# A change to a kernel

A Trainium2 kernel in Tile. Each change is traced through the code before it is run; then its result is given, and at the end why.

## The inputs

From the reference program:

~~~python
kernel_name = 'mk_gnn_resnorm_d1_gnn_r8_2b60a8'
~~~

The reference program's inputs, by name, type and shape:

~~~text
x: float32 [1250, 512]
src: int32 [40000]
dst: int32 [40000]
edge_attr_3: float32 [40000, 3]
edge_weight: float32 [40000]
L0_gnn_W1: float32 [128, 128]
L0_gnn_b1: float32 [128]
L0_gnn_W2: float32 [20, 384]
L0_gnn_b2: float32 [384]
L0_gnn_W3: float32 [128, 384]
L0_gnn_b3: float32 [384]
L0_gnn_U: float32 [128, 128]
L0_gnn_V: float32 [128, 128]
L0_gnn_Wu1: float32 [256, 128]
L0_gnn_bu1: float32 [128]
L0_gnn_Wu2: float32 [128, 384]
L0_gnn_bu2: float32 [384]
~~~

## The kernel

This version passes the check below. Parts that the changes do not touch are left out, as marked.

~~~python
import itertools
import math
from contextlib import ExitStack
import numpy as np
import concourse.bass as bass
import concourse.tile as tile
from concourse import mybir
from concourse._compat import with_exitstack
F32 = mybir.dt.float32
F16 = mybir.dt.float16
BF16 = mybir.dt.bfloat16
F32R = mybir.dt.float32r
I32 = mybir.dt.int32
AF = mybir.ActivationFunctionType
ALU = mybir.AluOpType
AX = mybir.AxisListType
PSUM = bass.MemoryType.PSUM
P = 128
C = 128
V = 3 * C
R_CUT = 1.4415
N_RBF = 20
EPS = 1e-05
MAGIC = 12582912.0
TWO_PI = float(np.nextafter(np.float32(2.0 * math.pi), np.float32(0.0)))
NORM = 0.5 * math.sqrt(2.0 / R_CUT)
FEAT = 32
BIAS_ROWS = 65
CARRY = 4
CHUNK = 512
TPC = CHUNK // P
# ... lines 32 to 37 stand in the diff
KEPT = P - 2 * MARGIN
LOW = 256
PARTS = 5
PACK = 4096.0
REC = 8
GROUP = 4
LEAD = 3
LAG = 2
def by_component(ap):
    return ap.rearrange("p (k c) -> p k c", k=3)
class Shared:
    pass
@with_exitstack
def gnn_resnorm(
    ctx: ExitStack,
    tc: tile.TileContext,
    x: bass.AP,
    src: bass.AP,
    dst: bass.AP,
    edge_attr: bass.AP,
    edge_weight: bass.AP,
    w1: bass.AP,
    b1: bass.AP,
    w2: bass.AP,
    b2: bass.AP,
    w3: bass.AP,
# ... lines 64 to 71 left out
):
    nc = tc.nc
    n_nodes, width = x.shape
    n_edges = src.shape[0]
    NB = -(-n_nodes // P)
    tail = n_nodes - (NB - 1) * P
    NCH = -(-n_edges // CHUNK)
    NGR = -(-NCH // CPG)
    NCP = NGR * CPG
    sh = Shared()
    sh.x, sh.src, sh.dst, sh.edge_attr, sh.edge_weight, sh.out = (
        x, src, dst, edge_attr, edge_weight, out,
    )
    sh.n_nodes, sh.width, sh.n_edges, sh.NB, sh.tail = n_nodes, width, n_edges, NB, tail
    sh.NCH, sh.NGR, sh.NCP = NCH, NGR, NCP
    const = ctx.enter_context(tc.tile_pool(name="const", bufs=1))
    fields = ctx.enter_context(tc.tile_pool(name="fields", bufs=1))
    sh.counts = fields.tile([P, NB, NGR * GSPAN + REACH - GSPAN], F16, name="counts")
    edges = sh.counts.rearrange("s a n -> s (a n)")[:NCP, : 10 * CHUNK].bitcast(F32)
    sh.att_r, sh.src_r, sh.wgt_r = (
        edges[:, a * CHUNK : (a + n) * CHUNK] for a, n in ((0, 3), (3, 1), (4, 1))
    )
# ... lines 94 to 97 left out
    full = n_edges // CHUNK
    rest = n_edges - full * CHUNK
    def load_edges(t, ap, per=1):
        flat = ap if per == 1 else ap.rearrange("e k -> (e k)")
        n = full * CHUNK * per
        nc.sync.dma_start(t[:full, :], flat[:n].rearrange("(c e) -> c e", e=CHUNK * per))
        if rest:
            nc.sync.dma_start(
                t[full : full + 1, : rest * per], flat[n:].rearrange("(o e) -> o e", o=1)
# ... lines 107 to 109 left out
    unfilled = full // 32 * 32
    nc.vector.memset(sh.att_r[unfilled:, :], 0.0)
    def numbers(shape, pattern, base, step, name):
        t = const.tile(shape, F32, name=name)
        nc.gpsimd.iota(
            t, pattern=pattern, base=base, channel_multiplier=step,
# ... lines 116 to 119 left out
    assert all(0 <= inside - (SHARE * c - MARGIN) < WIN for c in range(full, NCP))
# ... lines 121 to 123 left out
    first_last = slice(0, 3, 2)
    three = bias_f.rearrange("(r q) f -> r q f", q=32)[:, 0, :]
    nc.sync.dma_start(three[:, :V], b3.rearrange("(o f) -> o f", o=1).to_broadcast([3, V]))
    for h in range(2):
        nc.sync.dma_start(
            three[:, V + h * C : V + (h + 1) * C],
            bu2.rearrange("(h o c) -> h o c", o=1, c=C)[2 * h].to_broadcast([3, C]),
        )
    sh.nodes = const.tile([P, NB * width], F32, name="nodes")
    sh.xt = sh.nodes.rearrange("p (b f) -> p b f", f=width)
    size = CPG * (V + 2 * C)
    sh.more = const.tile([P, 3 * size], F32, name="more")
    sh.rooms = [
        t[:, k * size : (k + 1) * size].rearrange("p (t f) -> p t f", t=CPG)
        for t, n in ((sh.more, 3), (sh.nodes, 2)) for k in range(n)
    ]
    last = n_nodes + MARGIN - (NB - 1) * P
    warm = const.tile([P, 1], F32, name="warm")
    nc.vector.memset(warm, 0.0)
    nc.vector.memset(sh.xt[last // 32 * 32 :, NB - 1, :], 0.0)
# ... lines 144 to 149 left out
    load_all_nodes(nc.scalar, slice(V, width))
# ... lines 151 to 158 left out
    load_all_nodes(nc.gpsimd, slice(0, V))
    def load(engine, ap, shape, name):
        t = const.tile(shape, F32, name=name)
        engine.dma_start(t, ap)
        return t
    sh.h_t = const.tile([C, NB * P], F32, name="h_t")
    sh.w1_sb = load(nc.sync, w1, [C, C], "w1_sb")
    sh.b1_sb = load(nc.sync, b1.rearrange("(p o) -> p o", o=1), [C, 1], "b1_sb")
    sh.w3_sb = load(nc.sync, w3, [C, V], "w3_sb")
# ... lines 168 to 170 left out
    w2_sb = const.tile([P, V + CARRY], F32)
    nc.vector.memset(w2_sb, 0.0)
    for i in range(GROUP):
        nc.gpsimd.dma_start(w2_sb[i * FEAT : i * FEAT + N_RBF, :V], w2)
        nc.gpsimd.dma_start(
            w2_sb[i * FEAT + N_RBF : i * FEAT + N_RBF + 1, :V], b2.rearrange("(o f) -> o f", o=1)
        )
    sh.w2_sb = w2_sb
    sh.u_sb = load(nc.gpsimd, u, [C, C], "u_sb")
    sh.v_sb = load(nc.gpsimd, v, [C, C], "v_sb")
    sh.wu1_sb = load(nc.gpsimd, wu1.rearrange("(h p) f -> p h f", p=C), [C, 2, C], "wu1_sb")
    sh.bu1_sb = load(nc.gpsimd, bu1.rearrange("(p o) -> p o", o=1), [C, 1], "bu1_sb")
    sh.wu2_sb = load(
        nc.gpsimd, wu2.rearrange("p (h c) -> p h c", c=C)[:, first_last, :], [C, 2, C], "wu2_sb"
    )
    sh.b3, sh.bu2 = b3, bu2
# ... lines 187 to 194 left out
    sh.ones_r = const.tile([BIAS_ROWS, P], BF16, name="ones_r")
    nc.vector.tensor_copy(sh.ones_r, ones[:BIAS_ROWS, :])
    nc.vector.tensor_scalar(half_n, half_n, 0.5, None, op0=ALU.mult)
    sh.ones, sh.ident, sh.lane, sh.part, sh.half_n = ones, ident, lane, part, half_n
    row_i = front.tile([P, 1], I32)
    nc.vector.tensor_copy(row_i, part)
    nc.vector.tensor_scalar(row_i, row_i, -WIN, None, op0=ALU.bitwise_and)
# ... lines 202 to 207 left out
    nc.vector.tensor_scalar(w2_sb[:, V:], lane[:, :CARRY], own, None, op0=ALU.is_equal)
    nc.vector.scalar_tensor_tensor(
        place[:, 0:1], place[:, 2:3], float(SHARE - WIN) / WIN, part, op0=ALU.mult, op1=ALU.add
# ... lines 211 to 217 left out
    sh.sel = const.tile([P, 2, P], F32, name="sel")
# ... lines 219 to 226 left out
    nc.vector.tensor_scalar(ends[:, 1:2], ends[:, 1:2], float(WIN - 1), None, op0=ALU.is_gt)
# ... lines 228 to 234 left out
    sh.carried = fields.tile([P, NGR, TPC * CPG, CARRY], F32, name="carried")
    sh.attr, sh.local = sh.carried[:, :, :, :3], sh.carried[:, :, :, 3]
    sh.weight = fields.tile([P, NGR, TPC * CPG], F32, name="weight")
    sh.src_i = fields.tile([P, NGR, TPC * CPG], I32, name="src_i")
    sh.src_f = fields.tile([P, NGR, TPC * CPG], F32, name="src_f")
    def by_tile(ps, t, col, per, to, bufs=2):
# ... lines 241 to 244 left out
        nc.scalar.copy(
            to.rearrange("p g (i j) -> p i g j", i=TPC),
            tp[:, :, :NCP].rearrange("p i (g j) -> p i g j", j=CPG),
# ... lines 248 to 253 left out
        s_t = front.tile([C, 4 * P], F32, name="s_t", bufs=3)
        nc.vector.tensor_copy(s_t[:, : n * P], tp[:, : n * P])
        s_ts.append(s_t)
    def inner_layer(s_t, b0, n):
        hp = ps_front.tile([C, 4 * P], F32, name="pp", bufs=4)
        nc.tensor.matmul(hp[:, : n * P], sh.w1_sb, s_t[:, : n * P], start=True, stop=True)
        nc.scalar.activation(
            sh.h_t[:, b0 * P : (b0 + n) * P], hp[:, : n * P], AF.Silu, bias=sh.b1_sb
        )
    sh.by_tile = by_tile
    by_tile(ps_front, local_r, 0, 1, sh.local, 1)
    sh.table1 = tc.dram_tile([NB * P, V + 2 * C], F32, name="table1")
    sh.table2 = tc.dram_tile([NB * P, width], F32, name="table2")
    def make_rows(b0, n):
        row = sh.rooms[b0 // 4]
        for b in range(b0, b0 + n):
            pp = ps_front.tile([P, 4 * P], F32, name="pp", bufs=4)[:, :V]
            nc.tensor.matmul(pp, sh.ones_r, sh.bias[:, :V], start=True, stop=False)
            nc.tensor.matmul(
                pp, sh.h_t[:, b * P : (b + 1) * P], sh.w3_sb, start=False, stop=True
            )
            table_row(nc, sh, pp, b, row[:, b - b0, :])
    def make_sources(step):
        if step == 0:
            nc.vector.tensor_scalar(
                sh.src_r, sh.src_r.bitcast(I32), float(MARGIN), None, op0=ALU.add
# ... lines 280 to 285 stand in the diff
        turn_s(*span)
    inner_layer(s_ts[0], *spans[0])
    sh.bias = const.tile([BIAS_ROWS, V + 2 * C], BF16, name="bias")
    def split_bias(cols):
        left = bias_f[:BIAS_ROWS, cols]
        nc.vector.tensor_copy(sh.bias[:, cols], left)
        nc.vector.tensor_sub(left, left, sh.bias[:, cols])
        for row in range(32, BIAS_ROWS, 32):
            nc.vector.tensor_copy(sh.bias[row : row + 1, cols], bias_f[row : row + 1, cols])
        low_row = slice(BIAS_ROWS - 1, BIAS_ROWS)
        nc.vector.tensor_sub(
            sh.bias[low_row, cols], bias_f[low_row, cols], sh.bias[low_row, cols]
        )
    split_bias(slice(0, V))
    inner_layer(s_ts[1], *spans[1])
    turn_s(*spans[2])
    assert len(spans) == 3
    make_rows(*spans[0])
    make_sources(0)
    inner_layer(s_ts[2], *spans[2])
    make_rows(*spans[1])
    make_sources(1)
    make_rows(*spans[2])
    split_bias(slice(V, V + 2 * C))
    front_scope.close()
    misses_v = nc.values_load(missed_i[0:1, 0:1], min_val=0, max_val=n_edges)
# ... lines 312 to 318 left out
def by_sixteen(n):
    whole = n // 16 * 16
    return [(first, end) for first, end in ((0, whole), (whole, n)) if end > first]
def load_nodes(engine, sh, to, first, end, cols, at=0):
    low, high, node = places(sh, first)
    if end > first + 1:
        n = P * (end - first)
        engine.dma_start(
            to[:, first - at : end - at, cols],
# ... lines 328 to 330 left out
    for i, j in by_sixteen(high - low):
        engine.dma_start(to[low + i : low + j, first - at, cols], sh.x[node + i : node + j, cols])
def turns(nc, rbf, r, half_n, n):
# ... lines 334 to 336 left out
    nc.vector.tensor_mul(
        turn[:, :, :N_RBF],
        ratio[:, :, None].to_broadcast([P, n, N_RBF]),
        half_n[:, None, :].to_broadcast([P, n, N_RBF]),
# ... lines 341 to 350 left out
def damp(nc, rbf, r, wave, basis, n):
# ... lines 352 to 357 left out
    nc.vector.tensor_mul(
        basis[:, :, :N_RBF],
        wave[:, :, :N_RBF],
        cut[:, :, None].to_broadcast([P, n, N_RBF]),
    )
def second_table(tc, sh):
    nc = tc.nc
    NB, width, x1, ident = sh.NB, sh.width, sh.x1, sh.ident
    with tc.tile_pool(name="upd1", bufs=1) as one, tc.tile_pool(
        name="upd2", bufs=1
    ) as two, tc.tile_pool(name="ps_upd", bufs=1, space=PSUM) as ps_upd:
# ... lines 369 to 403 left out
        for b in range(NB):
# ... lines 405 to 421 left out
            nc.vector.tensor_mul(
                row[:, :V].rearrange("p (c k) -> p c k", k=3),
                vu[:, b, :].rearrange("p (c k) -> p c k", k=3),
                s13[:, 0, :, None].to_broadcast([P, C, 3]),
# ... lines 426 to 449 left out
def first_table(tc, sh):
    nc = tc.nc
    NB = sh.NB
    with tc.tile_pool(name="node1", bufs=1) as one, tc.tile_pool(
        name="node2", bufs=2
    ) as two, tc.tile_pool(name="ps_node", bufs=2, space=PSUM) as ps_node:
        s_t = one.tile([C, NB * P], F32)
        h_t = one.tile([C, NB * P], F32)
        for b0 in range(0, NB, 4):
            n = min(4, NB - b0)
            cols = slice(b0 * P, (b0 + n) * P)
# ... lines 461 to 469 left out
            nc.tensor.matmul(pp, sh.ones_r, sh.bias[:, :V], start=True, stop=False)
            nc.tensor.matmul(pp, h_t[:, b * P : (b + 1) * P], sh.w3_sb, start=False, stop=True)
            table_row(nc, sh, pp, b, two.tile([P, V + 2 * C], F32, name="row"))
def table_row(nc, sh, pp, b, row):
    nc.scalar.copy(row[:, V:], pp[:, C:])
    nc.vector.tensor_mul(
        row[:, :V].rearrange("p (k c) -> p k c", k=3),
        sh.xt[:, b, :V].rearrange("p (c k) -> p k c", k=3),
        pp[:, None, :C].to_broadcast([P, 3, C]),
    )
    nc.sync.dma_start(sh.table1[b * P : (b + 1) * P, :], row)
def windowed(tc, sh):
    nc = tc.nc
    NB, NGR, NCH, width = sh.NB, sh.NGR, sh.NCH, sh.width
    lane, ident = sh.lane, sh.ident
    last_rows = sh.n_edges - (NCH - 1) * CHUNK
    NP = NB * P
    BANK = 512
    EPG = TPC * CPG
    CASTS = 2
    assert NP == PARTS * LOW and P == 2 * GSPAN and WIN == 2 * SHARE and NGR == 2 * NB
    assert NB * width == 2 * CPG * (V + 2 * C)
    assert LOW == 2 * P and PARTS * REACH <= BANK and sh.n_nodes + MARGIN <= NP
    def lanes(g, i, j):
        c = g * CPG + j
# ... lines 495 to 501 stand in the diff
        return [j for j in range(CPG) if lanes(g, i, j)]
    def runs(g, i):
        out = []
        for j in tiles(g, i):
            if out and lanes(g, i, out[-1][-1]) == lanes(g, i, j):
                out[-1].append(j)
# ... lines 508 to 513 stand in the diff
        return max(i for i in range(TPC) if lanes(g, i, j))
    resid = tc.dram_tile([NP, width], F32, name="resid")
    spilled = tc.dram_tile([(NB + 2) * P, width], F32, name="spilled")
    counts = sh.counts
    by_group = counts.rearrange("s (p h) n -> s h p n", h=2)
    with tc.tile_pool(name="msg", bufs=4) as pool, tc.tile_pool(
        name="rbf", bufs=1
    ) as rbf, tc.manual_schedule(), ExitStack() as banks:
        number = pool.tile([P, LOW], F16, name="number", bufs=1)
        nc.gpsimd.iota(
            number, pattern=[[1, LOW]], base=0, channel_multiplier=0,
            allow_small_or_imprecise_dtypes=True,
        )
        turn = pool.tile([P, 2, N_RBF, EPG], F32, name="turn", bufs=1)
        upper, lower = (
            pool.tile([P, NB, width], F32R, name=name, bufs=1) for name in ("upper", "lower")
        )
        NE = NGR * EPG
        every = sh.weight.rearrange("p g t -> p (g t)")
        inv = pool.tile([P, V], F32, name="vv", bufs=1)[:, :NE]
        ratio = pool.tile([P, NE], F32, name="ratio", bufs=1)
        quarter = pool.tile([P, 1], F32, name="quarter", bufs=1)
        eps = pool.tile([P, 1], F32, name="eps", bufs=1)
        fade = pool.tile([P, NE], F32, name="fade", bufs=1)
        src_f = sh.src_f.rearrange("p g t -> p (g t)")
        low = pool.tile([P, NE], F32, name="low", bufs=1)
# ... lines 540 to 561 left out
        def split_sources(step):
            if step == 0:
                floors(part, LOW)
                nc.vector.scalar_tensor_tensor(
                    column, part[:, :, None].to_broadcast([P, NE, 2]), float(WIN),
                    sh.local.rearrange("p g t -> p (g t)")[:, :, None].to_broadcast([P, NE, 2]),
# ... lines 568 to 581 left out
        sums = {1: pool.tile([P, width], F32, name="sums_1", bufs=2)}
        nc.gpsimd.memset(sums[1][P - WIN :, :], 0.0)
        def work():
            return ps_work.tile([P, BANK], F32, name="work")
        rows_of, msgs, onehots, turned, hots, spread = {}, {}, {}, {}, {}, {}
# ... lines 587 to 589 left out
        def gather(t, behind=None):
            g, i = batches[t]
            rows_t = next(rooms)
            for j in tiles(g, i):
                n = lanes(g, i, j)
                got = nc.gpsimd.indirect_dma_start(
                    out=rows_t[:n, j, :],
                    out_offset=None,
                    in_=sh.table1,
                    in_offset=bass.IndirectOffsetOnAxis(
                        ap=sh.src_i[:n, g, i * CPG + j : i * CPG + j + 1], axis=0
                    ),
                )
                if behind is not None and j == 0:
                    tc.add_manual_dep(
                        got.ins, behind.ins.name, sync,
                        reason="so that rows come while PE is ahead of DVE",
                    )
            rows_of[t] = rows_t
        def make_turns(g, n, part):
            shape = [P, n, N_RBF, EPG]
            args = turn[:, :n].rearrange("p g n t -> p (g n t)")
            if part == 0:
                share = ratio[:, g * EPG : (g + n) * EPG].rearrange("p (g t) -> p g t", t=EPG)
                nc.vector.tensor_mul(
                    turn[:, :n], share[:, :, None, :].to_broadcast(shape),
                    sh.half_n[:, None, :, None].to_broadcast(shape),
# ... lines 617 to 625 left out
                nc.scalar.activation(args, args, AF.Sin, scale=TWO_PI)
        wholes = {}
        basis = pool.tile([P, EPG, FEAT], F32, name="basis", bufs=1)
        nc.gpsimd.memset(basis[:, :, N_RBF:], 0.0)
        nc.gpsimd.memset(basis[:, :, N_RBF], 1.0)
        def make_basis(g):
            nc.vector.tensor_mul(
                basis[:, :, :N_RBF],
                turn[:, (g + 1) % 2 if g else 0].rearrange("p n t -> p t n"),
                fade[:, g * EPG : (g + 1) * EPG, None].to_broadcast([P, EPG, N_RBF]),
            )
        def carry(g):
            nc.scalar.copy(basis[:, :, N_RBF + 1 : N_RBF + 1 + CARRY], sh.carried[:, g])
        def turn_basis(g):
            tp = work()
            for i in range(TPC):
                nc.tensor.transpose(
                    tp[:, i * P : (i + 1) * P],
                    basis[:, i * CPG : (i + 1) * CPG, :].rearrange("p t f -> p (t f)"), ident,
                )
            turned[g] = pool.tile([P, TPC, P], F32, name="basis_t", bufs=2)
            nc.scalar.copy(turned[g].rearrange("p i e -> p (i e)"), tp)
        def make_hot(t):
            hots[t] = pool.tile([P, CPG, WIN], F32, name="hot", bufs=2)
            for js, n, m in runs(*batches[t]):
                shape = [m, n, WIN]
# ... lines 652 to 658 stand in the diff
            spread[t] = pool.tile([P, CPG, 3, WIN], F32, name="spread", bufs=2)
            for js, n, m in runs(*batches[t]):
                shape = [m, n, 3, WIN]
# ... lines 662 to 668 stand in the diff
            onehots[t] = pool.tile([P, CPG, P], F16, name="one", bufs=3)
            for j in tiles(g, i):
                e = g * EPG + i * CPG + j
                nc.scalar.activation(
                    onehots[t][:, j, :], number[:, :P], AF.Abs, bias=low[:, e : e + 1]
                )
        def mark_sources(t):
            g, i = batches[t]
            for j in tiles(g, i):
                e = g * EPG + i * CPG + j
                one = onehots[t][:, j, :]
                nc.scalar.activation(
                    one, one, AF.Relu, scale=less[:, e : e + 1], bias=worth[:, e : e + 1]
                )
        def edge_factors(t):
            g, i = batches[t]
# ... lines 685 to 691 stand in the diff
        def messages(t):
            g, i = batches[t]
# ... lines 694 to 707 stand in the diff
            g, i = batches[t]
            pair = pool.tile([P, CPG, PARTS * WIN], F16, name="pair", bufs=2)
            for js, n, m in runs(g, i):
                e = g * EPG + i * CPG + js.start
                shape = [m, n, PARTS * WIN // 2, 2]
                nc.vector.tensor_tensor(
                    pair[:m, js, :].rearrange("p t (l h) -> p t l h", h=2),
                    number[:m, : PARTS * WIN].rearrange("p (l h) -> p l h", h=2)[
                        :, None
                    ].to_broadcast(shape),
                    column[:m, e : e + n, None, :].to_broadcast(shape),
                    op=ALU.is_equal,
                )
            pairs[t] = pair
        def add_messages(t):
            g, i = batches[t]
            if i == 0:
                aggs[g] = ps_sum.tile([P, width], F32, name="agg")
            agg, msg, js = aggs[g], msgs.pop(t), tiles(g, i)
            for j in js:
                m = lanes(g, i, j)
                nc.tensor.matmul(
                    agg[j * WIN : (j + 1) * WIN, :], hots[t][:m, j, :],
                    msg[:m, j, :width], start=(i == 0), stop=False, skip_group_check=True,
                )
            for c in range(3):
                for j in js:
                    m = lanes(g, i, j)
                    nc.tensor.matmul(
                        agg[j * WIN : (j + 1) * WIN, c * C : (c + 1) * C],
                        spread[t][:m, j, c, :], msg[:m, j, width:],
                        start=False, stop=(i == last_tile(g, j) and c == 2),
                        skip_group_check=True,
                    )
        def count_links(t):
            g, i = batches[t]
            if i == 0:
                adjs[g] = ps_sum.tile([P, BANK], F32, name="adj")
            adj, one, pair, js = adjs[g], onehots.pop(t), pairs.pop(t), tiles(g, i)
            to = adj[:, : PARTS * REACH].rearrange("s (p n) -> s p n", n=REACH)
            for j in js:
                m = lanes(g, i, j)
                at = j * SHARE
                nc.tensor.matmul(
                    to[:, :, at : at + WIN], one[:m, j, :],
                    pair[:m, j, :].rearrange("e (p n) -> e p n", n=WIN),
                    start=(i == 0 and j == js[0]), stop=(i == last_tile(g, j)),
                    skip_group_check=True,
                )
        def close_group(g):
            agg, rows = aggs.pop(g), group_rows(g)
            if g % 2 == 0:
                assert rows == P
# ... lines 761 to 769 stand in the diff
            high = pool.tile([P, PARTS, REACH], F32, name="high", bufs=1)[:, :, : reach(g)]
            nc.scalar.activation(high, adj, AF.Identity, scale=1.0 / PACK, bias=magic[:, 0:1])
            both = pool.tile([P, 2, PARTS, REACH], F16, name="both", bufs=1)[:, :, :, : reach(g)]
            nc.scalar.activation(both[:, 1], high, AF.Identity, bias=magic[:, 1:2])
            boths[g] = both
            if g % 2 and g + 2 < NGR:
# ... lines 776 to 781 stand in the diff
                both[:, 0], both[:, 1], -PACK, links(g), op0=ALU.mult, op1=ALU.add
            )
            del adjs[g]
        def keep_counts(g):
            both = boths.pop(g)
            new = REACH - GSPAN if g else 0
            nc.vector.tensor_copy(
                by_group[:, :, :, g * GSPAN + new : g * GSPAN + reach(g)], both[:, :, :, new:]
            )
            if g:
                to = by_group[:, :, :, g * GSPAN : (g + 1) * GSPAN - (2 * GSPAN - REACH)]
                nc.vector.tensor_add(to, to, both[:, :, :, : REACH - GSPAN])
        boths = {}
        def reach(g):
            return tiles(g, 0)[-1] * SHARE + WIN
        def links(g):
            return adjs[g][:, : PARTS * REACH].rearrange("s (p n) -> s p n", n=REACH)[:, :, : reach(g)]
        x1s = {}
        blks = {}
        def sum_block(b, k):
            if k == 0:
                blks[b] = (
                    work() if b < NB - 1 else ps_sum.tile([P, BANK], F32, name="begun")
                )
            nc.tensor.matmul(
                blks[b], sh.sel[:, k, :], sums.pop(2 * b + k), start=(k == 0), stop=(k == 1)
            )
        node_x = pool.tile([P, width], F32, name="node_x", bufs=1)
        nc.gpsimd.memset(node_x, 0.0)
# ... lines 811 to 817 stand in the diff
            x1 = pool.tile([P, width], F32, name="x1", bufs=2)
            nc.vector.tensor_add(
                x1[:, :V].rearrange("p (c k) -> p k c", k=3),
                xb[:, :V].rearrange("p (c k) -> p k c", k=3),
                by_component(blk[:, :V]),
            )
            nc.vector.tensor_add(x1[:, V:], xb[:, V:], blk[:, V:])
            x1s[b] = x1
        def keep_rest(b):
            both = sh.h_t[:, :width]
            nc.vector.tensor_add(both, x1s[b], node_x)
            nc.sync.dma_start(resid[b * P : (b + 1) * P, :], both)
        upd = {}
        by_vector = NB - 2, NB - 1
        def turn_nodes(b):
            tp = work()
            for i in range(4):
                nc.tensor.transpose(
                    tp[:, i * P : (i + 1) * P], x1s[b][:, i * C : (i + 1) * C], ident
                )
            x_t = pool.tile([P, 4, P], F32, name="x_t", bufs=1)
            nc.scalar.copy(x_t.rearrange("p i n -> p (i n)"), tp)
            upd[b] = [x_t]
        def times_u(b):
            (x_t,) = upd[b]
            vu_p = work()
# ... lines 844 to 850 left out
        def times_uv(b):
# ... lines 852 to 862 left out
        def over_parts(out, flat, first):
            parts = flat.rearrange("p (c k) -> p k c", k=3)
            for k in range(3):
                lhs, rhs = (parts[:, k, :], ident) if first else (ident, parts[:, k, :])
# ... lines 867 to 874 left out
        def lengths(b):
# ... lines 876 to 882 left out
        def root(b):
# ... lines 884 to 887 left out
        def hidden(b):
# ... lines 889 to 893 left out
        def curve(b):
# ... lines 895 to 902 left out
        def factors(b):
# ... lines 904 to 911 left out
        def scale_row(b):
            vu, vv, h_t, s1 = upd[b]
            row = x1s[b][:, :V]
            nc.vector.tensor_mul(
                row.rearrange("p (c k) -> p c k", k=3),
                vu.rearrange("p (c k) -> p c k", k=3),
                s1[:, :, None].to_broadcast([P, C, 3]),
            )
        def dot_row(b):
# ... lines 921 to 940 left out
        def part_row(b, k):
            cols = slice(0, width if b < NB - 1 else V)
# ... lines 943 to 947 left out
        accs, rest = {}, {}
        ACCS = 1 + 2 + CPG
        def accumulator(b):
# ... lines 951 to 958 left out
            return eb[:, b - 3, :]
# ... lines 960 to 970 left out
        def load_rest(first):
# ... lines 972 to 974 left out
            for k in range(n):
                b = first + k
                rest[b] = to[:, k, :]
        def add_begun(bs):
            for b in bs:
                for part in partial.pop(b):
                    nc.gpsimd.tensor_add(rest[b], rest[b], part)
        casts = {}
        def cast_counts(copy, name, bufs, size, blocks):
            to = pool.tile([P, size, P], F32R, name=name, bufs=bufs)
            n = 0
            for begin, end, b, wide in blocks:
                m = (end - begin) * wide
                view = counts[:, begin:end, b * P : (b + wide) * P]
                if wide > 1:
                    assert end == begin + 1
                    view = view.rearrange("s a (b n) -> s (a b) n", n=P)
                copy(to[:, n : n + m, :], view)
                for k in range(m):
                    casts[(begin, b + k) if wide > 1 else (begin + k, b)] = to[:, n + k, :]
                n += m
        def products(acc, b, first, end, start, stop):
            for a in range(first, end):
                for k, rows in enumerate((upper, lower)):
                    nc.tensor.matmul(
                        acc, casts[a, b], rows[:, a, :],
                        start=(start and a == first and k == 0),
                        stop=(stop and a == end - 1 and k == 1),
                    )
        begun, partial = {}, {}
        def begin_out(chain, a):
            b, begin, end = chain
            if a == begin:
                accs[b] = ps_sum.tile([P, BANK], F32, name="begun")
            products(accs[b], b, a, a + 1, a == begin, a == end - 1)
            if a == end - 1:
# ... lines 1011 to 1014 left out
        def add_out(b, first, end):
# ... lines 1016 to 1018 left out
            products(accs[b], b, first, end, new, end == NB)
        ending = {}
        def end_out(b):
            row = rest.pop(b)
# ... lines 1023 to 1027 left out
            scale = pool.tile([P, 2], F32, name="scale")
            nc.scalar.activation(scale[:, 0:1], moments[:, 1:2], AF.Sqrt, bias=eps)
            nc.scalar.activation(scale[:, 1:2], moments[:, 0:1], AF.Identity, scale=-1.0)
            ending[b] = row, scale, moments[:, 0:1]
        def norm_out(b, engine=None):
            row, scale, mean = ending.pop(b)
            nc.vector.reciprocal(scale[:, 0:1], scale[:, 0:1])
            if engine is None:
                nc.scalar.activation(scale[:, 1:2], scale[:, 1:2], AF.Identity, scale=scale[:, 0:1])
                nc.scalar.activation(
                    row, row, AF.Identity, scale=scale[:, 0:1], bias=scale[:, 1:2]
                )
            else:
                engine.tensor_scalar(
                    row, row, mean, scale[:, 0:1], op0=ALU.subtract, op1=ALU.mult
                )
            low, high, node = places(sh, b)
            for i, j in by_sixteen(high - low):
                nc.sync.dma_start(sh.out[node + i : node + j, :], row[low + i : low + j, :])
        last_step = {}
        for t, (g, _) in enumerate(batches):
            last_step[g] = t
        first, early, late, dve = {}, {}, {}, {}
        def at(when, step, rank, fn, *args):
            when.setdefault(step, []).append((rank, fn, args))
        for g in range(NGR):
# ... lines 1054 to 1060 stand in the diff
                at(early, t, 5, mark_sources, t + 1)
        for g in range(1, NGR, 2):
            base, n = 4 * g - 4, min(2, NGR - g)
            at(dve, max(0, base - 3), 4, make_turns, g, n, 0)
            at(dve, max(0, base - 2), 5, make_turns, g, n, 1)
            at(dve, base - 1 if base else 1, 6, make_turns, g, n, 2)
            at(dve, base + 1, 7, make_turns, g, n, 3)
            at(dve, base + 2, 5, make_basis, g)
            at(early, base + 2, 7, carry, g)
            at(first, base + 3, 1, turn_basis, g)
            if n > 1:
                at(dve, base + 3, 4, make_basis, g + 1)
                at(early, base + 3, 7, carry, g + 1)
                at(early, base + 5, 1, turn_basis, g + 1)
        begins, ends = [], {}
        for b in range(NB):
            begin = last_step[2 * b + 1] + 1
            begins.append(begin)
            if b < NB - 1:
                assert begin == 8 * b + 8
                at(late, begin, 1, sum_block, b, 0)
                at(first, begin + 1, 1, sum_block, b, 1)
                links_at = (
                    (dve, 1, 1, take_block), (dve, 4, 3, keep_rest), (early, 3, 6, turn_nodes),
                    (early, 4, 1, times_u), (late, 4, 1, times_uv), (late, 5, 1, lengths),
                    (first, 6, 3, root), (late, 6, 1, hidden), (first, 7, 1, curve),
                    (late, 7, 1, factors), (dve, 8, 1, scale_row),
# ... lines 1088 to 1095 stand in the diff
                    (early, 2, 1, times_u), (late, 2, 1, times_uv), (late, 3, 1, lengths),
                    (first, 4, 3, root), (early, 4, 1, hidden), (first, 5, 1, curve),
                    (early, 5, 1, factors), (dve, 6, 1, scale_row),
                    (dve, 6, 1, dot_row),
# ... lines 1100 to 1106 stand in the diff
                at(when, begin + step, rank, fn, b)
            when, step, rank = last
# ... lines 1109 to 1115 stand in the diff
                parts = ((dve, end, 9),) * 2 if b < NB - 1 else ((dve, end - 1, 2),)
            for k, (when, step, rank) in enumerate(parts):
                at(when, step, rank, part_row, b, k)
        chains = (
            (0, 0, 3), (1, 0, 3), (2, 0, 3), (3, 0, 4), (4, 0, 4), (5, 0, 5),
            (0, 3, 5), (1, 3, 5), (6, 0, 6), (2, 3, 6), (7, 0, 7), (3, 4, 7),
        )
        row_order = sorted(chains)
        for b, _, end in row_order:
            begun[b] = end
        units = [(chain, a) for chain in chains for a in range(*chain[1:])]
        slots = (
            (0, early), (1, late), (2, late), (3, late), (4, early),
            (4, late), (5, late), (6, late), (7, early), (7, late),
        )
        after = 0
        free_slots = [(8 * c + step, when) for c in range(4, NB) for step, when in slots]
        for chain, a in units:
            ready = max(ends[a] + 4, last_step[2 * chain[0] + 1] + 4, after)
            while free_slots[0][0] < ready:
                free_slots.pop(0)
            step, when = free_slots.pop(0)
            if a == chain[1]:
                block = (a, chain[2], chain[0], 1)
                at(dve, step - 1, 9, cast_counts, nc.scalar.copy, "cast", CASTS, NB - 1, [block])
            at(when, step, 8, begin_out, chain, a)
            after = step + 1 if a == chain[2] - 1 else step
        free = last_step[NGR - 1] + 2
        at(dve, NT - 3, 8, load_rest, 0)
        for k, first_row in enumerate(range(0, len(chains), 5)):
            at(dve, NT - 2 + k, 8, load_begun, first_row)
        at(dve, NT + 1, 8, load_rest, 5)
        for step, bs in ((NT, (0, 1)), (NT + 1, (2, 3, 4)), (NT + 4, (5, 6, 7))):
            at(dve, step, 10, add_begun, bs)
# ... lines 1150 to 1154 left out
        spare = [(when, step) for step in range(free, ends[NB - 1] + 1) for when in (first, early, late)]
        for n, (b, a) in enumerate(units):
            when, step = spare[n * len(spare) // len(units)]
            at(when, step, 7, add_out, b, a, a + 1)
        copy = nc.gpsimd.tensor_copy
        at(
            dve, NT + 2, 8, cast_counts, copy, "cast_last", 1, NB + 2,
            [(old, NB, 0, NB), (begun[ACCS], old, ACCS, 1)],
        )
        for step, bs in (
            (NT - 2, (4, 5)), (NT - 2, (6, 3, 0)), (NT + 2, (1, 2)), (NT + 3, (ACCS + 1,)),
            (NT + 5, (old,)),
        ):
            blocks = [(begun.get(b, 0), old, b, 1) for b in bs]
            at(dve, step, 9, cast_counts, copy, "cast", CASTS, NB - 1, blocks)
        def run(when, step):
            for _, fn, args in sorted(when.get(step, []), key=lambda task: task[0]):
# ... lines 1172 to 1177 left out
        uv_sb = pool.tile([C, C], F32, name="uv", bufs=1)
        with tc.tile_pool(name="ps_rows", bufs=1, space=PSUM) as ps_rows:
            turn_weights()
            ratios()
            cosines()
            for k in range(3):
                make_turns(0, 1, k)
                turn_attr(k)
            make_turns(0, 1, 3)
            fades(0)
            fades(1)
            make_basis(0)
            carry(0)
            split_sources(0)
            split_sources(1)
            ut_p = ps_rows.tile([C, C], F32, name="ut")
            nc.tensor.transpose(ut_p, sh.u_sb, ident)
            ut = pool.tile([C, P], F32, name="n_t", bufs=1)
            nc.scalar.copy(ut, ut_p)
            uv_p = ps_rows.tile([C, C], F32, name="uv_p")
            nc.tensor.matmul(uv_p, ut, sh.v_sb, start=True, stop=True)
            nc.scalar.copy(uv_sb, uv_p)
        ps_work = banks.enter_context(tc.tile_pool(name="ps_work", bufs=1, space=PSUM))
        ps_sum = banks.enter_context(tc.tile_pool(name="ps_sum", bufs=1, space=PSUM))
        eb = ps_work.tile([P, CPG, BANK], F32, name="eb")
        turn_basis(0)
# ... lines 1204 to 1209 stand in the diff
        for t in range(max(*first, *early, *late, *dve) + 1):
            if t < NT:
                messages(t)
            run(first, t)
            if 1 <= t <= NT:
# ... lines 1215 to 1224 stand in the diff
        for b in (0, 4, 5, 6, 3, 1):
            add_out(b, old, NB)
        order = (0, 4, 5, 6, 3, 1, 2, ACCS, ACCS + 1, old)
        end_out(0)
        for b in order[6:9]:
            add_out(b, begun.get(b, 0), NB)
        for k in range(1, NB):
            if k > 1:
                norm_out(order[k - 2])
            if k == NB - 1:
                norm_out(order[k - 1])
            end_out(order[k])
            if order[k] == 1:
                add_out(old, 0, NB)
        norm_out(order[-1], nc.vector)
def general(tc, sh):
    with ExitStack() as ctx:
        _general(ctx, tc, sh)
def _general(ctx, tc, sh):
    nc = tc.nc
    n_edges, width, NB = sh.n_edges, sh.width, sh.NB
    lane, ident = sh.lane, sh.ident
    nc.vector.memset(sh.xt[:, NB - 1, :], 0.0)
    nc.scalar.dma_start(
        sh.xt[:, : NB - 1, :], sh.x[: (NB - 1) * P, :].rearrange("(b p) f -> p b f", p=P)
# ... lines 1250 to 1254 left out
    NG = n_edges // (GROUP * P) + NB
    NT = NG * GROUP
    edges = ctx.enter_context(tc.tile_pool(name="edges", bufs=1))
    sh.bu2_sb = edges.tile([P, 2, C], F32, name="bu2_sb")
    for h, first in ((0, 0), (1, 2 * C)):
# ... lines 1260 to 1276 left out
    assert EJ <= sh.NGR * TPC * CPG
    weight_e = sh.weight.rearrange("p g t -> p (g t)")[:EP, :EJ]
    nc.sync.dma_start(weight_e, sh.edge_weight.rearrange("(p j) -> p j", p=EP))
    before = edges.tile([P, P], F32)
    diff = sort_pool.tile([P, P], I32)
    nc.gpsimd.iota(diff, pattern=[[1, P]], base=0, channel_multiplier=-1)
    nc.vector.tensor_scalar(before, diff, 0.0, None, op0=ALU.is_gt)
# ... lines 1284 to 1292 left out
    records = tc.dram_tile([P * NT, REC], F32, name="records")
    sums1 = tc.dram_tile([NG * P, width], F32, name="sums1")
    sums2 = tc.dram_tile([NG * P, width], F32, name="sums2")
    slots = edges.tile([P, NT, REC], F32)
# ... lines 1297 to 1299 left out
    nc.sync.dma_start(records.rearrange("(p t) f -> p t f", t=NT), slots)
# ... lines 1301 to 1310 left out
    assert EJ <= width
# ... lines 1312 to 1321 left out
    end = edges.tile([P, NB], F32)
    first = sort_pool.tile([EP, NB], F32)
    with tc.tile_pool(name="ps_sort", bufs=1, space=PSUM) as ps_sort:
# ... lines 1325 to 1335 left out
        nc.vector.tensor_tensor_scan(end, ones[:, :NB], groups, 0.0, op0=ALU.mult, op1=ALU.add)
        nc.vector.tensor_sub(start, end, groups)
# ... lines 1338 to 1346 left out
    slot = sort_pool.tile([EP, EJ], F32)
# ... lines 1348 to 1355 left out
    nc.vector.scalar_tensor_tensor(row_i, lane_i, float(NT), tile_i, op0=ALU.mult, op1=ALU.add)
# ... lines 1357 to 1374 left out
    nc.vector.tensor_scalar(last_f, end, -1.0, float(P), op0=ALU.add, op1=ALU.mult)
    last_i = edges.tile([P, NB], I32)
    nc.vector.tensor_scalar(last_i, last_f, sh.part, None, op0=ALU.add)
    sort_scope.close()
    got = nc.sync.dma_start(slots, records.rearrange("(p t) f -> p t f", t=NT))
# ... lines 1380 to 1382 left out
    src_i = edges.tile([P, NT], I32)
    nc.vector.tensor_copy(src_i, slots[:, :, 5])
    basis = edges.tile([P, NT, FEAT], F32)
# ... lines 1386 to 1388 left out
    TQ = NT // NQ
    with tc.tile_pool(name="rbf", bufs=2) as rbf:
        for q in range(NQ):
            ts = slice(q * TQ, (q + 1) * TQ)
            wave = waves(nc, rbf, turns(nc, rbf, slots[:, ts, 3], sh.half_n, TQ), TQ)
            damp(nc, rbf, slots[:, ts, 3], wave, basis[:, ts, :], TQ)
    def edge_sums(table, sums, begin, finish, add, pool, ps_agg):
        wide = table.shape[1]
        hots, aggs = {}, {}
        running = [zeros]
        def close_group(g):
# ... lines 1400 to 1403 left out
            nc.sync.dma_start(sums[g * P : (g + 1) * P, :], total_g)
            running[0] = total_g
        for step in range(NT + LAG):
            t = step
            if t < NT:
# ... lines 1409 to 1415 left out
                begin(t, rows_t)
                hots[t] = pool.tile([P, P], F32, name="hot", bufs=4)
                nc.vector.tensor_scalar(hots[t], lane, slots[:, t, 4:5], None, op0=ALU.is_equal)
            t = step - LAG
# ... lines 1420 to 1429 left out
        for b in range(NB):
            block = pool.tile([P, width], F32, name="block", bufs=4)
            nc.gpsimd.indirect_dma_start(
                out=block,
                out_offset=None,
                in_=sums,
# ... lines 1436 to 1438 left out
    with tc.tile_pool(name="msg", bufs=4) as pool, tc.tile_pool(
# ... lines 1440 to 1442 left out
    ) as ps_bt, tc.manual_schedule():
# ... lines 1444 to 1451 left out
        def edge_factors(t):
            g, i = divmod(t, GROUP)
            if i == 0 and g + 1 < NG:
                turn_basis(g + 1)
            ebs[t] = ps_eb.tile([P, V], F32, name="eb")
            rows = slice(i * FEAT, i * FEAT + N_RBF + 1)
            nc.tensor.matmul(
                ebs[t], basis_t[g][rows, :], sh.w2_sb[rows, :V], start=True, stop=True
            )
        def begin1(t, rows_t):
            if t + LEAD < NT:
                edge_factors(t + LEAD)
            eb = ebs.pop(t)
            msg = pool.tile([P, V + 2 * C], F32, name="msg")
            nc.vector.tensor_mul(msg[:, V:], rows_t[:, V:], eb[:, C:])
            along = pool.tile([P, V], F32, name="along")
            for k in range(3):
                nc.scalar.activation(
                    along[:, k * C : (k + 1) * C], msg[:, V + C :], AF.Copy,
                    scale=slots[:, t, k : k + 1],
                )
            nc.vector.tensor_mul(
                by_component(msg[:, :V]),
                by_component(rows_t[:, :V]),
                eb[:, None, :C].to_broadcast([P, 3, C]),
            )
            msgs[t] = msg, along
        def finish1(t):
            msg, along = msgs.pop(t)
            nc.vector.tensor_add(msg[:, :V], msg[:, :V], along)
            return msg[:, : V + C]
# ... lines 1483 to 1490 left out
        for t in range(LEAD):
            edge_factors(t)
# ... lines 1493 to 1512 left out
def kernel(**inputs):
# ... lines 1514 to 1517 left out
    for name in _INS:
        a = np.ascontiguousarray(inputs[name])
        arrays[f"in_{name}_dram"] = a
        args.append(
            nc.dram_tensor(
                f"in_{name}_dram", a.shape, mybir.dt.from_np(a.dtype), kind="ExternalInput"
            ).ap()
        )
    for i, (shape, dtype) in enumerate(_OUTS):
        args.append(
            nc.dram_tensor(
                f"out_{i}_dram", shape, mybir.dt.from_np(np.dtype(dtype)), kind="ExternalOutput"
# ... lines 1530 to 1535 left out
~~~

## The check

Each version is built for the chip and then run in the instruction-level simulator with its race detector on. The run must end, and the outputs must be finite and agree with the reference within bounds. A version can fail by a data race, a semaphore race, a deadlock, NaN or inf, wrong values, a read of memory that it has not written, or a refusal by the build. The simulator fills memory that was never written with NaN and refuses most reads of bytes that still belong to an earlier tile. Tile gives a tile its slot at its first write; tiles of one tag take their slots in the order in which the code first writes them, while other ready work may be reordered; a deadlock over slots is found when the kernel is built.

## Change 1, to the kernel above

~~~diff
--- before.py
+++ after.py
@@ -32,6 +32,7 @@
 CPG = 4
 SHARE = 16
 MARGIN = 8
+NOWHERE = -1000.0
 WIN = SHARE + 2 * MARGIN
 GSPAN = CPG * SHARE
 REACH = GSPAN - SHARE + WIN
@@ -280,6 +281,11 @@
             )
             return
         by_tile(ps_front, sh.src_r, 0, 1, sh.src_f, 1)
+        if rest % P:
+            c, i = full, rest // P
+            nc.vector.memset(
+                sh.local[rest % P :, c // CPG, i * CPG + c % CPG : i * CPG + c % CPG + 1], NOWHERE
+            )
         nc.vector.tensor_copy(sh.src_i, sh.src_f)
     spans = [(b0, min(4, NB - b0)) for b0 in range(0, NB, 4)]
     for span in spans[:-1]:
@@ -495,7 +501,7 @@
         if c >= NCH:
             return 0
         n = CHUNK if c < NCH - 1 else last_rows
-        return max(0, min(P, n - i * P))
+        return P if n > i * P else 0
     batches = [(g, i) for g in range(NGR) for i in range(TPC) if lanes(g, i, 0)]
     NT = len(batches)
     def tiles(g, i):
@@ -508,6 +514,10 @@
             else:
                 out.append([j])
         return [(slice(js[0], js[-1] + 1), len(js), lanes(g, i, js[0])) for js in out]
+    def room_of(t):
+        g, i = batches[t]
+        first = CPG // 2 if i and i % 2 == 0 and len(tiles(g, i)) <= CPG // 2 else 0
+        return lambda js: slice(js.start + first, js.stop + first)
     def group_rows(g):
         return max(j + 1 for j in range(CPG) if lanes(g, 0, j)) * WIN
     def last_tile(g, j):
@@ -652,7 +662,7 @@
                 nc.vector.tensor_tensor(
                     hots[t][:m, js, :],
                     lane[:m, None, :WIN].to_broadcast(shape),
-                    eb[:m, js, V + 3 : V + 4].to_broadcast(shape),
+                    eb[:m, room_of(t)(js), V + 3 : V + 4].to_broadcast(shape),
                     op=ALU.is_equal,
                 )
         def make_spread(t):
@@ -662,7 +672,7 @@
                 nc.vector.tensor_mul(
                     spread[t][:m, js],
                     hots[t][:m, js, None, :].to_broadcast(shape),
-                    eb[:m, js, V : V + 3, None].to_broadcast(shape),
+                    eb[:m, room_of(t)(js), V : V + 3, None].to_broadcast(shape),
                 )
         def distances(t):
             g, i = batches[t]
@@ -685,7 +695,8 @@
             for j in tiles(g, i):
                 rows = slice(j * FEAT, j * FEAT + N_RBF + 1 + CARRY)
                 made = nc.tensor.matmul(
-                    eb[:, j, : V + CARRY], turned[g][rows, i, :], sh.w2_sb[rows, :],
+                    eb[:, room_of(t)(slice(j, j + 1)).start, : V + CARRY],
+                    turned[g][rows, i, :], sh.w2_sb[rows, :],
                     start=True, stop=True,
                 )
             return made
@@ -694,14 +705,16 @@
             msg = rows_of.pop(t)
             make_hot(t)
             for js, n, m in runs(g, i):
-                nc.vector.tensor_mul(msg[:m, js, V:], msg[:m, js, V:], eb[:m, js, C:V])
+                nc.vector.tensor_mul(
+                    msg[:m, js, V:], msg[:m, js, V:], eb[:m, room_of(t)(js), C:V]
+                )
             make_pair(t)
             make_spread(t)
             for js, n, m in runs(g, i):
                 nc.vector.tensor_mul(
                     msg[:m, js, :V].rearrange("p t (k c) -> p t k c", k=3),
                     msg[:m, js, :V].rearrange("p t (k c) -> p t k c", k=3),
-                    eb[:m, js, None, :C].to_broadcast([m, n, 3, C]),
+                    eb[:m, room_of(t)(js), None, :C].to_broadcast([m, n, 3, C]),
                 )
             msgs[t] = msg
         def make_pair(t):
@@ -761,9 +774,6 @@
                 sums[g] = pool.tile([P, width], F32, name="sums_0", bufs=1)
                 nc.scalar.copy(sums[g], agg)
             else:
-                if rows < KEPT:
-                    assert rows == P - WIN
-                    nc.vector.memset(sums[g][rows:KEPT, :], 0.0)
                 own = min(rows, KEPT)
                 nc.scalar.copy(sums[g][:own, :], agg[:own, :])
             adj = links(g)
@@ -776,6 +786,11 @@
                 assert rows == P
                 sums[g + 2] = pool.tile([P, width], F32, name="sums_1", bufs=2)
                 nc.scalar.copy(sums[g + 2][P - WIN :, :], agg[P - WIN :, :])
+        def clear_rest(g):
+            rows = group_rows(g)
+            if rows < KEPT:
+                assert rows == P - WIN
+                nc.gpsimd.memset(sums[g][rows:KEPT, :], 0.0)
         def low_counts(g):
             both = boths[g]
             nc.vector.scalar_tensor_tensor(
@@ -811,7 +826,7 @@
         def fetch_nodes(b):
             if b == NB - 1:
                 rows = sh.n_nodes + MARGIN - b * P
-                nc.vector.memset(node_x[rows // 32 * 32 :, :], 0.0)
+                nc.gpsimd.memset(node_x[rows // 32 * 32 :, :], 0.0)
             load_nodes(nc.sync, sh, node_x[:, None, :], b, b + 1, slice(0, width), b)
         def take_block(b):
             blk, xb = blks.pop(b), node_x
@@ -1054,7 +1069,10 @@
             end = last_step[g] + 1
             at(early, end, 0, close_group, g)
             at(dve, end, 5, low_counts, g)
-            at(dve, end + (2 if g % 2 else 3), 3, keep_counts, g)
+            at(
+                dve, end + (2 if g % 2 else 3), 9 if g == NGR - 2 else 3, keep_counts, g
+            )
+        at(dve, NT - 3, 1, clear_rest, NGR - 1)
         for t in range(NT):
             if t + 1 < NT:
                 at(first, t, 9, distances, t + 1)
@@ -1088,8 +1106,16 @@
                     (dve, 9 if begin + 10 < NT else 8, 3, dot_row),
                 )
                 last = (early, 10, 6)
+                if b == NB - 2:
+                    links_at = (
+                        (dve, 1, 1, take_block), (dve, 2, 3, keep_rest), (late, 2, 6, turn_nodes),
+                        (early, 3, 1, times_u), (late, 3, 1, times_uv), (late, 4, 1, lengths),
+                        (first, 5, 3, root), (late, 5, 1, hidden), (first, 6, 1, curve),
+                        (late, 6, 1, factors), (dve, 7, 1, scale_row), (dve, 7, 3, dot_row),
+                    )
+                    last = (first, 8, 1)
             else:
-                at(late, begin - 2, 9, sum_block, b, 0)
+                at(early, begin, 1, sum_block, b, 0)
                 at(late, begin, 1, sum_block, b, 1)
                 links_at = (
                     (dve, 0, 3, take_block), (dve, 1, 2, keep_rest), (early, 1, 6, turn_nodes),
@@ -1100,7 +1126,7 @@
                 )
                 last = (first, 7, 1)
             if b in by_vector:
-                for step in (4, 8) if b < NB - 1 else (2, 6):
+                for step in (3, 7) if b < NB - 1 else (2, 6):
                     at(dve, begin + step, 4, add_parts, b)
             at(dve, begin - 3, 9, fetch_nodes, b)
             for when, step, rank, fn in links_at:
@@ -1109,7 +1135,7 @@
             if begin + step < NT:
                 ends[b] = end = begin + step
                 at(when, end, rank, end_row, b)
-                parts = (first, end + 1, 2), (dve, end + 3, 2)
+                parts = (first, end + 1, 2), (dve, NT - 2 if b == NB - 3 else end + 3, 2)
             else:
                 ends[b] = end = begin + min(step, 9)
                 at(first, end, 1, end_row, b)
@@ -1204,6 +1230,12 @@
         distances(0)
         mark_sources(0)
         ahead = 3
+        twos = [t for t in range(NT) if len(tiles(*batches[t])) <= CPG // 2]
+        assert twos == [NT - 3, NT - 2, NT - 1]
+        def soon(t):
+            if t < twos[0] - 1:
+                return t + 1, t + 2
+            return (t + 2 if t > twos[0] - 1 else t + 1), min(t + 3, NT)
         for t in range(min(ahead, NT)):
             gather(t)
         edge_factors(0)
@@ -1215,10 +1247,10 @@
                 add_messages(t - 1)
                 count_links(t - 1)
             run(early, t)
-            if t + 1 < NT:
-                made = edge_factors(t + 1)
+            for t1 in range(*soon(t)):
+                made = edge_factors(t1)
             if t + ahead < NT:
-                gather(t + ahead, made)
+                gather(t + ahead, made if t + ahead < NT - 3 else None)
             run(late, t)
             run(dve, t)
         assert NB == ACCS + 3
~~~

### Trace

**Step 1. The hunks in order.**
- `NOWHERE = -1000.0` is a new constant.
- `make_sources` step 1 memsets one column of `sh.local` below row `rest % P`.
- `lanes` returns P or 0, which widens gathers, runs and matmuls in the last chunk.
- `room_of(t)` is new and chooses banks of `eb` in `make_hot`, `make_spread`, `edge_factors` and `messages`.
- `close_group` loses a vector memset of `sums[g][rows:KEPT]`. `clear_rest` does it on Pool, at dve NT-3.
- `fetch_nodes` memsets `node_x` on Pool.
- `keep_counts(NGR-2)` moves from rank 3 to 9.
- Block NB-2 has its own schedule. `sum_block(NB-1, 0)` moves from late begin-2 to early begin.
- `add_parts` steps become 3, 7. The second `part_row` of NB-3 goes to NT-2.
- `soon` issues some `edge_factors` earlier, and the last three gathers lose their manual dependency.

**Step 2. Sizes.** `NP == PARTS * LOW` gives 1280, so NB = 10 and NGR = 20. `NB * width == 2 * CPG * (V + 2 * C)` gives width 512. KEPT = 112 and REACH = 80. The removed branch asserted `rows == P - WIN` = 96, which fits a last group of three chunks: NCH = 79, full = 78. The new assertion on `twos` needs i = 1, 2, 3 of group 19 to have two tiles, so `rest` must be at most 128. `n_edges` is `src.shape[0]`, which the printed inputs give as 40000. 40000 edges (rest = 64) fits every printed constraint. Then NT = 80 and `twos` = 77, 78, 79.

**Step 3. The new memset.** c = 78, i = 0 gives `sh.local[64:, 19, 2:3]`. Readers use column `i * CPG + j` = 2 of group 19, the same cell. `by_tile(... sh.local, 1)` is traced earlier, and `carry` and `split_sources` later, so Tile orders all three. The start partition is 64 for rest = 64. Another remainder could make the start doubtful, but the printed inputs fix it at 64.

**Step 4. Do 64 padding edges now add anything?** `count_links` uses `one[:128]` against `pair[:128]`. The printed part of `column` is 32*part + local, at most 128 - 1000 = -872, while `number` runs over 0..159, so `pair` is zero there. `eb[..., V+3]` carries -1000 through w2's selector column, and `lane[:, :WIN]` holds 0..31, so `hots` is zero and so is `spread`. The w2 rows for carried values are zero in the first V columns, so the filter values of real edges do not change.

**Step 5. Is zero times the padding message finite?** `gather` now reads `src_i` for lanes 64..127. The step 0 `tensor_scalar` covers the whole of `sh.src_r` and the conversion to `src_i` covers every column, so the passing version already needs those bytes written. Their value is set in lines left out. A zero word becomes row 8, inside `table1`. The weight's padding also lies in lines left out. The passing code already takes ratios, fades and transposes over all 128 partitions, mixing padding lanes into the same PE transposes. That makes finite padding likely, but no printed line proves it. This is the residual risk.

**Step 6. Can an `eb` bank be overwritten before its read?** `room_of` shifts by 2 only for i = 2 with two tiles, which is t = 78.
- At t = 75, `soon` is (76, 77): one batch, rooms 0..2.
- At t = 76, it is (77, 79): batch 77 goes to rooms 0, 1 and batch 78 to rooms 2, 3, after `messages(76)` has read rooms 0..2.
- At t = 77, it is (79, 80): batch 79 goes to rooms 0, 1, after `messages(77)`.
- At t = 78 the range (80, 80) is empty, and at 79 so is (81, 80).

Every batch is made once. Each reader applies the same `room_of(t)`. Rooms are whole 2 KiB banks. `turned[19]` comes from `turn_basis(19)` at first 75, before step 76.

**Step 7. `clear_rest`.** `sums[19]` is created in `close_group(17)` at early 72, whose ScalarE copy writes rows 96..127. Pool zeros 96..111 at step 77. `close_group(19)` at early 80 copies rows 0..95 only. The first reader is `sum_block(9, 1)` at late 80. The content equals the earlier one. The operand is SBUF, so Pool may write it.

**Step 8. `node_x`.** `fetch_nodes(9)` runs at dve 77. Its last earlier readers are `take_block(8)` at 73 and `keep_rest(8)` at 74, both traced first. With n_nodes 1250 the Pool memset starts at 96, and the load DMA follows on the same tile under Tile's dependency.

**Step 9. Block 8's chain and the single `work` slot.** begin = 72: sum blocks at late 72 and first 73, take 73, `turn_nodes` late 74, `turn_basis(19)` first 75, `times_u` early 75, `times_uv` and `add_parts` 75, lengths 76, root and hidden 77, curve and factors 78, scale, dot and `add_parts` 79, `end_row` first 80. All twelve links remain and are in dependency order. `turn_nodes` copies its work tile out at once, so `turn_basis(19)` finds the slot releasable. Block 7's vu and vv finish with `dot_row(7)` at dve 73, before `times_uv(8)` at 75. Block 9 starts its work tiles at 81.

**Step 10. Can the `begun` tag deadlock?** Its slot is shared by the chains and `sum_block(9, 0)`. Walking `units` through `free_slots`: the first chain takes 32, 33, 38; chain (7, 0, 7) takes 67 late to 71 late; chain (3, 4, 7) takes 72 early, 73 late, 74 late. No chain is open after 74, so a first write at early 80 finds no open chain. `sums[18]` exists from 76. `take_block(9)` at dve 80 reads before any `add_out` at 81. Changing `ends[8]` from 81 to 80 touches no chain unit, since a is at most 6, and block 8's parts at dve 80 precede those additions.

**Step 11. Counts and x1.** `keep_counts(18)` stays in dve 79, before `close_group(19)` rewrites the single `both` at early 80. Its columns start at 1152, and `cast_last` reads them at 82 rank 8, after `keep_counts(19)` at rank 3. `part_row(7, 1)` at 78 precedes `x1(9)` at dve 80, which needs `x1(7)`'s slot. The body of `part_row` is left out; its only printed line selects columns.

**Step 12. The gathers without `behind`.** That dependency's stated reason is pacing. Tile still tracks room reuse and `src_i`, and the program order on Pool holds no backward wait.

**Step 13. Weighing.** No printed line leads to a failure. The riskiest new access is the use of padding lanes 64..127 in gather and matmul. The `NOWHERE` memset closes their contribution provided the padding is finite, which the full-partition passes already require. A pass is the forecast, with residual doubt over the unseen fills.

Verdict before the run: it passes the check (chance of passing: 86 in 100).

### Result

The version passed the check. It also gave the right result on a Trainium2 chip.

## Why change 1 passed

A near version deadlocked:

~~~text
DeadlockException: Deadlock detected!
Tile both_5724 (needed by I-5725, InstActivation from kernel.py::783) is waiting for a slot of tag 'both' (without tag= or offset=, a tile's tag is its name) of pool 'msg' (bufs=1); all of that tag's slots are held by both_5585.
If the tiles on a line above must be live at the same time, raise bufs= for their tag or give some of them another tag.
  line 1562, in kernel: with tile.TileContext(nc) as tc:
~~~

From that version to this one:

~~~diff
--- before.py
+++ after.py
@@ -1070,5 +1070,7 @@
             at(early, end, 0, close_group, g)
             at(dve, end, 5, low_counts, g)
-            at(dve, NT if g == NGR - 2 else end + (2 if g % 2 else 3), 9, keep_counts, g)
+            at(
+                dve, end + (2 if g % 2 else 3), 9 if g == NGR - 2 else 3, keep_counts, g
+            )
         at(dve, NT - 3, 1, clear_rest, NGR - 1)
         for t in range(NT):
~~~

The tag `both` has one slot: `both = pool.tile([P, 2, PARTS, REACH], F16, name="both", bufs=1)`. `close_group(g)` makes a new tile of it, first written by `nc.scalar.activation(both[:, 1], ...)`. The old tile is free only after `keep_counts` of the previous group has read it.

With 40000 edges, group 18 ends at t = 75, so `end` = 76 and `end + 3` = 79. `run(dve, 79)` is traced before `run(early, 80)`, where `close_group(19)` writes the next tile. The new rank 9 only moves the task later within step 79.

The near version had `NT if g == NGR - 2`, which is dve 80. The message fits: `both_5724`, needed by the activation I-5725, waits for the tag's only slot, held by `both_5585`. That these are the tiles of groups 19 and 18 is likely; the message gives no group. The rule, one slot freed only after the last use of its tile, fits the code's `bufs=1` and the message. The build stopped, so the near version gave no program.

The trace in hindsight. The forecast was right. Step 11 decided it: `keep_counts(18)` in dve 79, before `close_group(19)` takes the single `both` at early 80. The near version's deadlock confirms that this order matters. Steps 2 and 8 rest on the sizes in the printed inputs, 40000 edges and 1250 nodes. Step 3's start partition rests on that edge count, step 5 on left-out fills, and step 11's remark on `part_row` on a left-out body. The pass and the right chip result settle, for these inputs, the doubts over finite padding.

To carry over. When a task that reads a tile of a `bufs=1` tag is moved later in a hand-made schedule, work out its step and its place within the step, and check that it is still traced before the task that first writes the tag's next tile.
